# A change to a kernel

A Trainium2 kernel in raw Bass. Each change is traced through the code before it is run; then its result is given, and at the end why.

## The inputs

From the reference program:

~~~python
kernel_name = 'mk_vit_tower_d1_tok_img1024_r4_73d1cf'
~~~

The reference program's inputs, by name, type and shape:

~~~text
x: float32 [16, 3, 256, 256]
L0_tok_scharr: float32 [2, 1, 3, 3]
L0_attn_w_qkv: float32 [3072, 256]
L0_attn_w_out: float32 [256, 1024]
L0_ffn_sim_matrix: float32 [256, 16]
L0_ffn_gates: float32 [16]
L0_ffn_q_proj: float32 [16, 256, 128]
L0_ffn_k_proj: float32 [16, 256, 128]
L0_ffn_v_proj: float32 [16, 256, 128]
L0_ffn_o_proj: float32 [16, 128, 256]
~~~

## The kernel

This version passes the check below. Parts that the changes do not touch are left out, as marked.

~~~python
from contextlib import ExitStack
import numpy as np
import concourse.bass as bass
from concourse import mybir
F32 = mybir.dt.float32
F32R = mybir.dt.float32r
U32 = mybir.dt.uint32
ALU = mybir.AluOpType
ACT = mybir.ActivationFunctionType
AX_X = mybir.AxisListType.X
P = 128
IMAGES, CHANNELS, ROWS, COLS = 16, 3, 256, 256
TT = ROWS // P
CT = COLS // P
HEADS, HEAD_DIM, WINDOW = 16, 64, 64
HALF = HEAD_DIM // 2
PAIRS = HEADS // 2
GROUPS = HEADS // 4
# ... lines 19 to 24 stand in the diff
LN_EPS, RMS_EPS = 1e-5, 1e-6
MASKED = -1e9
EXCLUDED = 1e29
EXPERTS, EXPERT_DIM = 16, 128
EXPERT_COLS = 3 * EXPERT_DIM
SCORE_SCALE = float(EXPERT_DIM) ** -0.5
def positive(eng, sem, count):
    if isinstance(count, int) and count <= 0:
        return
    eng.wait_ge(sem, count)
def shape_constants():
    freq = 1.0 / np.float32(10000.0) ** (np.arange(0, HEAD_DIM, 2, dtype=np.float32) / np.float32(HEAD_DIM))
    angle = np.outer(np.arange(ROWS, dtype=np.float32), freq.astype(np.float32)).astype(np.float32)
    cos, sin = np.cos(angle).T, np.sin(angle).T
    cos, sin = np.tile(cos, (4, 1)), np.tile(sin, (4, 1))
    rope_k = np.stack([cos, -sin, sin], 1).astype(np.float32)
    rope_q = (rope_k * np.float32(HEAD_DIM ** -0.5)).astype(np.float32)
    mask = np.full((P, BLOCKS, KEYS), MASKED, np.float32)
# ... lines 43 to 46 left out
                q = WINDOW * b + r
                if q >= key and q - key <= WINDOW:
                    mask[r, b, c] = mask[WINDOW + r, b, c] = 0.0
    row = np.zeros((P, 3, P), np.float32)
    for dy in range(3):
        for m in range(P):
# ... lines 53 to 61 stand in the diff
def key_of(block, column):
    if block == 0:
        return column
    if block % 2:
        return WINDOW * (block - 1) + column
    return WINDOW * block + column if column < WINDOW else WINDOW * (block - 1) + column - WINDOW
def reversed_halves(ap):
    (part, (step, two), inner) = ap.ap
    return bass.AP(tensor=ap.tensor, offset=ap.offset + step, ap=[list(part), [-step, two], list(inner)])
def build(nc, x, scharr, scharr_last, w_qkv, w_out, sim, gates, w_moe, w_moe_out, rope, mask, row, edge, identity, numbers, out,
          stop_after_a=False):
    with ExitStack() as ctx:
        def sem(name):
            return ctx.enter_context(nc.semaphore(name))
        def sb(name, shape, dt=F32, scope=ctx):
            return scope.enter_context(nc.sbuf_tensor(name, shape, dt))
        bank = [ctx.enter_context(nc.psum_tensor(f"bank{i}", [P, 512], F32)) for i in range(8)]
        h_all = sb("h_all", [P, IMAGES * TT, COLS])
# ... lines 80 to 82 left out
        a_scope = ctx.enter_context(ExitStack())
        a = lambda name, shape, dt=F32: sb(name, shape, dt, a_scope)
        w_hi = a("w_hi", [P, CT, GROUPS, GROUP_COLS], F32R)
        w_lo = a("w_lo", [P, CT, GROUPS, GROUP_COLS], F32R)
        wo_hi = a("wo_hi", [P, PAIRS, COLS], F32R)
        wo_lo = a("wo_lo", [P, PAIRS, COLS], F32R)
# ... lines 89 to 102 stand in the diff
        spread = a("spread", [P, TT])
        rstd = a("rstd", [P, TT])
        xn = a("xn", [P, TT, COLS])
        x_hi = a("x_hi", [P, CT, ROWS], F32R)
        x_lo = a("x_lo", [P, CT, ROWS], F32R)
        own_part = a("own_part", [P, 2, 2, ROWS])
        other_part = a("other_part", [P, 2, 2, ROWS])
        rotated = a("rotated", [P, 2, 2, 2, ROWS])
        qk = a("qk", [P, PAIRS, 2, ROWS])
# ... lines 112 to 117 stand in the diff
        inv_total = a("inv_total", [P, 2, BLOCKS])
        prob_t = a("prob_t", [P, 2, BLOCKS, P])
        o_hi = a("o_hi", [P, 2, ROWS], F32R)
        o_lo = a("o_lo", [P, 2, ROWS], F32R)
        scores_bank = bank[0:2]
        q_bank, k_bank = bank[2], bank[3]
        v_bank, o_bank, out_bank, misc_bank = bank[4], bank[5], bank[6], bank[7]
        taps_loaded = sem("taps_loaded")
        const_loaded = sem("const_loaded")
        minus_half_set = sem("minus_half_set")
        borders_zero = sem("borders_zero")
        band_part = sem("band_part")
        band_ready = sem("band_ready")
        raw_loaded = [sem(f"raw_loaded{i}") for i in range(RAW_SLOTS)]
        w_hi_ready = sem("w_hi_ready")
        w_lo_ready = sem("w_lo_ready")
        x_loaded = sem("x_loaded")
# ... lines 135 to 140 stand in the diff
        h_done = sem("h_done")
        stats_done = sem("stats_done")
        moments_done = sem("moments_done")
        spread_done = sem("spread_done")
        rstd_done = sem("rstd_done")
        xn_done = sem("xn_done")
# ... lines 147 to 161 left out
        norm_done = sem("norm_done")
        t_done = sem("t_done")
        pt_evac = sem("pt_evac")
        o_done = sem("o_done")
        o_hi_done = sem("o_hi_done")
        o_lo_done = sem("o_lo_done")
# ... lines 168 to 176 stand in the diff
            if n < CT * GROUPS:
                g, ct = n // CT, n % CT
                return (w_qkv[ct * P:(ct + 1) * P, g, :], slot[:, 0:GROUP_COLS], w_hi[:, ct, g, :], w_lo[:, ct, g, :])
            pair = 2 * (n - CT * GROUPS)
            return (w_out[pair * P:(pair + 2) * P, :].rearrange("(a p) c -> p a c", p=P),
                    slot[:, 0:2 * COLS].rearrange("p (a c) -> p a c", a=2),
                    wo_hi[:, pair:pair + 2, :], wo_lo[:, pair:pair + 2, :])
        def tiles(image):
            return bass.ds(image * TT, TT)
# ... lines 186 to 193 left out
            with eng.Fori(1, IMAGES - 3) as n:
                body(n, True, True, True)
            body(IMAGES - 3, True, True, False)
            body(IMAGES - 2, True, False, False)
            body(IMAGES - 1, False, False, False)
        block = ctx.enter_context(nc.Block())
# ... lines 200 to 211 stand in the diff
                    for half in range(2):
                        to = HEAD_DIM * (j % 2) + HALF * half
                        sp.dma_start(qk[to:to + HALF, 2 * g + j // 2, :, :],
                                     rotated[HALF * j:HALF * (j + 1), g % 2, :, half, :]).then_inc(moved[g], 16)
            def move_values(m, g):
                sp.wait_ge(v_evac, GROUPS * m + g + 1)
                sp.dma_start(v_cross[0:WINDOW, g, :], v[0:WINDOW, g, 1, :]).then_inc(v_crossed[g], 16)
                sp.dma_start(v_cross[WINDOW:P, g, :], v[WINDOW:P, g, 0, :]).then_inc(v_crossed[g], 16)
            def load_chunk(n):
                if n >= RAW_SLOTS:
                    sp.wait_ge(w_hi_ready, n - RAW_SLOTS + 1)
                    sp.wait_ge(w_lo_ready, n - RAW_SLOTS + 1)
                src, slot, _, _ = raw_chunk(n)
                sp.dma_start(slot, src).then_inc(raw_loaded[n % RAW_SLOTS], 16)
            sp.dma_start(taps[:, :, :, :].rearrange("p a b c -> p (a b c)"),
# ... lines 227 to 235 stand in the diff
            load_halo(0)
            load_chunk(2)
            load_chunk(3)
            sp.dma_start(rope_t[:, :, :, :], rope).then_inc(const_loaded, 16)
            sp.dma_start(mask_t[:, :, :], mask).then_inc(const_loaded, 16)
            for n in range(4, CHUNKS):
# ... lines 242 to 246 left out
            def body(n, project, edges, load):
                for g in range(GROUPS):
                    if edges and g == 0:
# ... lines 250 to 253 left out
            bodies_a(sp, body)
            if stop_after_a:
                sp.wait_ge(resid_done, IMAGES)
                sp.dma_start(out.rearrange("b (t p) c -> p (b t) c", p=P), h_all[:, :, :]).then_inc(stored, 16)
                sp.wait_ge(stored, 16)
        @block.gpsimd
        def _(pool):
# ... lines 261 to 269 left out
            def rotate(m, g, which):
                pool.wait_ge(rope_mul, 2 * (GROUPS * m + g) + which + 1)
                if which == 0:
                    if g >= 2:
                        pool.wait_ge(moved[g - 2], 16 * MOVES * (m + 1))
                    else:
                        positive(pool, moved[g + 2], 16 * MOVES * m)
                nc.gpsimd.tensor_tensor(rotated[:, g % 2, which, :, :], own_part[:, which, :, :],
                                        other_part[:, which, :, :], ALU.add).then_inc(rope_add, 1)
            def normalise(n, p):
                pool.wait_ge(recip_done, PAIRS * n + p + 1)
                nc.gpsimd.tensor_tensor(prob[:, p % 2, :, :], prob[:, p % 2, :, :],
                                        inv_total[:, p % 2, :].unsqueeze(2).to_broadcast([P, BLOCKS, KEYS]),
                                        ALU.mult).then_inc(norm_done, 1)
# ... lines 284 to 293 left out
            def body(n, project, edges, load):
                for p in range(PAIRS):
# ... lines 296 to 299 left out
                    if edges and p == 2:
                        add_edges(n + 2)
                    if edges and p == 4:
                        inverse_root(n + 2)
            bodies_a(pool, body)
        @block.scalar
        def _(act):
            def load_image(f):
                positive(act, gray_done, f)
# ... lines 309 to 318 stand in the diff
                    positive(act, h_done, f)
                src = (v_bank, misc_bank)[which]
                nc.scalar.activation(abs_e[:, which, :, :], src[:, :].rearrange("p (t c) -> p t c", t=TT),
                                     ACT.Abs, scale=0.5).then_inc(abs_done, 1)
            def split_x(f):
                act.wait_ge(xt_done, f + 1)
                positive(act, v_done, GROUPS * f)
                nc.scalar.activation(x_hi[:, :, :], misc_bank[:, :].rearrange("p (t c) -> p t c", t=CT),
                                     ACT.Copy).then_inc(x_hi_done, 1)
            def values(m, g):
                act.wait_ge(v_done, GROUPS * m + g + 1)
                positive(act, o_done, PAIRS * (m - 1) + 2 * g + 2)
                nc.scalar.activation(v[:, g, :, :], v_bank[:, :].rearrange("p (t c) -> p t c", t=TT),
                                     ACT.Copy).then_inc(v_evac, 1)
            def exponent(n, p, blocks):
                if blocks[0] == 0:
                    act.wait_ge(max_done, PAIRS * n + p + 1)
                    positive(act, t_done, PAIRS * n + p - 1)
                for b in blocks:
                    last = nc.scalar.activation(prob[:, p % 2, b, :], masked[:, p % 2, b, :], ACT.Exp,
# ... lines 339 to 342 left out
            def transposed(n, p):
                act.wait_ge(t_done, PAIRS * n + p + 1)
                positive(act, o_done, PAIRS * n + p - 1)
                nc.scalar.activation(prob_t[:, p % 2, :, :],
                                     scores_bank[p % 2][:, :].rearrange("p (b c) -> p b c", b=BLOCKS),
                                     ACT.Copy).then_inc(pt_evac, 1)
            def split_o(n, p):
                act.wait_ge(o_done, PAIRS * n + p + 1)
                nc.scalar.activation(o_hi[:, p % 2, :], o_bank[:, (p % 2) * ROWS:(p % 2 + 1) * ROWS],
                                     ACT.Copy).then_inc(o_hi_done, 1)
# ... lines 353 to 358 stand in the diff
                nc.scalar.activation(hi, slot, ACT.Copy).then_inc(w_hi_ready, 1)
                if n == 3:
# ... lines 361 to 366 stand in the diff
            values(0, 0)
            values(0, 1)
# ... lines 369 to 382 stand in the diff
                        edge_size(n + 2, 1)
                        transposed(n, p)
                        split_o(n, p)
                    else:
                        transposed(n, p)
                        if edges and p == PAIRS - 1:
# ... lines 389 to 391 left out
                        if p == PAIRS - 1:
                            split_o(n, p)
                        if following:
                            exponent(n, p + 1, range(2, BLOCKS))
                        if p < PAIRS - 1:
# ... lines 397 to 404 stand in the diff
            def gray_green(f):
                dve.wait_ge(gray_first, f + 1)
                nc.vector.scalar_tensor_tensor(out=gray[:, :, 1:COLS + 1], in0=x_in[:, 1, :, :], scalar=GRAY[1],
                                               in1=gray[:, :, 1:COLS + 1], op0=ALU.mult,
                                               op1=ALU.add).then_inc(gray_second, 1)
            def gray_blue(f):
                dve.wait_ge(gray_second, f + 1)
# ... lines 412 to 417 stand in the diff
                    last = nc.vector.bn_stats(stats[:, t, :], h_all[:, bass.ds(f * TT + t, 1), :])
                last.then_inc(stats_done, 1)
            def layer_moments(f):
                dve.wait_ge(stats_done, f + 1)
                nc.vector.memset(carrier[:, :], 0.0)
# ... lines 423 to 426 left out
                nc.vector.tensor_scalar(spread[:, :], moments[:, :, 1], 1.0 + RMS_EPS, LN_EPS * RMS_EPS,
                                        ALU.mult, ALU.add).then_inc(spread_done, 1)
            def layer_norm(f):
                dve.wait_ge(rstd_done, f + 1)
                positive(dve, xt_done, f)
                for t in range(TT):
                    last = nc.vector.tensor_scalar(xn[:, t:t + 1, :], h_all[:, bass.ds(f * TT + t, 1), :],
                                                   moments[:, t, 0:1], rstd[:, t:t + 1],
                                                   ALU.subtract, ALU.mult)
                last.then_inc(xn_done, 1)
            def split_x(f):
                dve.wait_ge(x_hi_done, f + 1)
                nc.vector.tensor_tensor(x_lo[:, :, :], misc_bank[:, :].rearrange("p (t c) -> p t c", t=CT),
                                        x_hi[:, :, :].bitcast(F32), ALU.subtract).then_inc(x_lo_done, 1)
            def rotate(m, g, which):
                src = (q_bank, k_bank)[which][:, :].rearrange("p (a c) -> p a c", a=2)
                done = 2 * (GROUPS * m + g) + which
                dve.wait_ge(qk_done, done + 1)
                positive(dve, rope_add, done - 1)
                nc.vector.tensor_tensor(own_part[:, which, :, :], src,
                                        rope_t[:, which, 0:1, :].to_broadcast([P, 2, ROWS]), ALU.mult)
                nc.vector.tensor_tensor(other_part[:, which, :, :], reversed_halves(src),
                                        rope_t[:, which, 1:3, :], ALU.mult).then_inc(rope_mul, 1)
            def mask_scores(n, p):
                done = PAIRS * n + p
                dve.wait_ge(s_done, done + 1)
                positive(dve, exp_done, done - 1)
                nc.vector.tensor_tensor(masked[:, p % 2, :, :],
                                        scores_bank[p % 2][:, :].rearrange("p (b c) -> p b c", b=BLOCKS),
                                        mask_t[:, :, :], ALU.add).then_inc(masked_done, 1)
            def row_max(n, p):
                dve.wait_ge(masked_done, PAIRS * n + p + 1)
                nc.vector.tensor_reduce(neg_max[:, p % 2, :], masked[:, p % 2, :, :], AX_X, ALU.max,
                                        negate=True).then_inc(max_done, 1)
            def inverse_total(n, p):
                dve.wait_ge(exp_done, PAIRS * n + p + 1)
                positive(dve, norm_done, PAIRS * n + p - 1)
                nc.vector.reciprocal(inv_total[:, p % 2, :], total[:, p % 2, :]).then_inc(recip_done, 1)
            def split_o(n, p):
                dve.wait_ge(o_hi_done, PAIRS * n + p + 1)
                nc.vector.tensor_tensor(o_lo[:, p % 2, :], o_bank[:, (p % 2) * ROWS:(p % 2 + 1) * ROWS],
                                        o_hi[:, p % 2, :].bitcast(F32), ALU.subtract).then_inc(o_lo_done, 1)
            def residual(n):
                dve.wait_ge(out_done, n + 1)
                nc.vector.tensor_tensor(h_all[:, tiles(n), :], out_bank[:, :].rearrange("p (t c) -> p t c", t=TT),
# ... lines 472 to 481 stand in the diff
                for f in range(2):
                    for dx in range(3):
                        tap = taps[:, f, dy, dx:dx + 1]
                        if dy == 0:
                            last = nc.vector.tensor_scalar(band[:, f, dx, :], row_t[:, 0, :], tap, None, ALU.mult)
                        else:
                            last = nc.vector.scalar_tensor_tensor(
                                out=band[:, f, dx, :], in0=row_t[:, dy, :], scalar=tap, in1=band[:, f, dx, :],
                                op0=ALU.mult, op1=ALU.add)
                last.then_inc(band_part if dy < 2 else band_ready, 1)
                if dy == 0:
# ... lines 493 to 498 stand in the diff
                nc.vector.tensor_tensor(lo, slot, hi.bitcast(F32), ALU.subtract).then_inc(w_lo_ready, 1)
                if n == 3:
                    layer_stats(0)
                    layer_moments(0)
                    gray_green(1)
# ... lines 504 to 509 stand in the diff
            for g in range(GROUPS):
                rotate(0, g, 0)
                if g == 2:
                    layer_stats(1)
                    layer_moments(1)
# ... lines 515 to 520 stand in the diff
                row_max(0, p)
            inverse_total(0, 0)
            def body(n, project, edges, load):
                for p in range(PAIRS):
                    following = project or p < PAIRS - 1
                    if p:
                        split_o(n, p - 1)
                        if following:
                            mask_scores(n, p + 1)
                            row_max(n, p + 1)
                    if project:
# ... lines 532 to 550 stand in the diff
                residual(n)
            bodies_a(dve, body)
# ... lines 553 to 570 stand in the diff
                for ct in range(CT):
                    for t in range(TT):
                        last = nc.tensor.transpose(misc_bank[:, ct * ROWS + t * P:ct * ROWS + (t + 1) * P],
                                                   xn[:, t, ct * P:(ct + 1) * P], ident[:, :])
                last.then_inc(xt_done, 1)
            def three_passes(dst, stationary, moving, terms, **flags):
                passes = [(s, m) for k in range(terms) for s, m in ((0, 0), (0, 1), (1, 0))]
                for i, (s, m) in enumerate(passes):
                    k = i // 3
                    last = nc.tensor.matmul(dst, stationary[s](k), moving[m](k),
                                            start=(i == 0), stop=(i == len(passes) - 1), **flags)
                return last
            def project_qk(m, g, which):
                if g == 0 and which == 0:
                    pe.wait_ge(x_lo_done, m + 1)
                dst = (q_bank, k_bank)[which]
                positive(pe, rope_mul, 2 * (GROUPS * m + g) + which - 1)
                for half in range(2):
                    at = (2 * which + half) * P
                    last = three_passes(
                        dst[:, half * ROWS:(half + 1) * ROWS],
                        [lambda k, w=w: w[:, k, g, at:at + P] for w in (w_hi, w_lo)],
                        [lambda k, t=t: t[:, k, :] for t in (x_hi, x_lo)], CT)
                last.then_inc(qk_done, 1)
            def project_v(m, g, t, edges):
                if t == 0:
                    positive(pe, v_evac, GROUPS * m + g)
                    if edges:
                        pe.wait_ge(abs_done, 2 * (m + 1) + 1)
                at = 4 * P
                last = three_passes(
                    v_bank[:, t * COLS:(t + 1) * COLS],
                    [lambda k, s=s: s[:, k, t * P:(t + 1) * P] for s in (x_hi, x_lo)],
                    [lambda k, w=w: w[:, k, g, at:at + 4 * HEAD_DIM] for w in (w_hi, w_lo)], CT)
                if t == TT - 1:
                    last.then_inc(v_done, 1)
            def scores(n, p):
                pair = p % PAIRS
                for b in range(BLOCKS):
                    for head in range(2):
# ... lines 611 to 614 left out
                        else:
                            own = qk[rows, pair, 1, WINDOW * b:WINDOW * (b + 1)]
                            keys = bass.AP(tensor=own.tensor, offset=own.offset,
                                           ap=[list(own.ap[0]), [-WINDOW, 2], [1, WINDOW]])
# ... lines 619 to 630 left out
            def attend(n, p):
# ... lines 632 to 635 left out
                positive(pe, o_lo_done, PAIRS * n + p)
                pe.wait_ge(pt_evac, PAIRS * n + p + 1)
                for b in range(BLOCKS):
                    for head in range(2):
                        at = HEAD_DIM * (2 * (p % 2) + head)
                        vals = v_cross[:, g, at:at + HEAD_DIM] if b == 2 else v[:, g, b // 2, at:at + HEAD_DIM]
# ... lines 642 to 646 left out
            def project_out(n, p):
                pe.wait_ge(o_lo_done, PAIRS * n + p + 1)
                if p == 0:
                    positive(pe, resid_done, n)
                for t in range(TT):
                    for s, w in ((o_hi, wo_hi), (o_hi, wo_lo), (o_lo, wo_hi)):
                        first = p == 0 and t == 0 and w is wo_hi and s is o_hi
                        last = nc.tensor.matmul(out_bank[:, t * COLS:(t + 1) * COLS],
                                                s[:, p % 2, t * P:(t + 1) * P], w[:, p, :],
# ... lines 656 to 663 stand in the diff
            for g in range(GROUPS):
                pe.wait_ge(w_lo_ready, CT * (g + 1))
                project_qk(0, g, 0)
                project_qk(0, g, 1)
                if g == 0:
                    pe.wait_ge(abs_done, 1)
# ... lines 670 to 678 left out
            def body(n, project, edges, load):
                for p in range(PAIRS):
# ... lines 681 to 683 left out
                    if edges and p == 2:
# ... lines 685 to 692 left out
                    if project and p < PAIRS - 1:
                        project_v(n + 1, g, part, edges and p == 2)
                    if p:
                        project_out(n, p - 1)
                    if edges and p == PAIRS - 2:
# ... lines 698 to 707 left out
        mo_hi = b_("mo_hi", [P, EXPERTS, COLS], F32R)
        mo_lo = b_("mo_lo", [P, EXPERTS, COLS], F32R)
        raw = b_("raw", [P, 2, 4 * COLS])
# ... lines 711 to 721 left out
        m_xn = b_("m_xn", [P, TT, COLS])
# ... lines 723 to 743 left out
        out_part = b_("out_part", [P, 2, TT, COLS])
# ... lines 745 to 782 left out
        shifted = sem("shifted")
# ... lines 784 to 818 left out
        def _(sp):
            sp.wait_ge(resid_done, IMAGES)
            sp.dma_start(sim_t[:, :, :], sim.rearrange("(a p) e -> p a e", p=P)).then_inc(m_const_loaded, 16)
            sp.dma_start(gate_t[:, :], gates.partition_broadcast(P)).then_inc(m_const_loaded, 16)
            sp.dma_start(expert_no[:, :], numbers).then_inc(m_const_loaded, 16)
            for n in range(M_CHUNKS):
                positive(sp, m_hi_ready, m_split_before(n))
                positive(sp, m_lo_ready, m_split_before(n))
                src, slot, _, _ = m_chunk(n)
                sp.dma_start(slot, src).then_inc(m_raw_loaded[m_slot_of[n]], 16)
        @block.gpsimd
        def _(pool):
# ... lines 831 to 842 left out
            def body(b, project, front):
                if front:
                    roots(b + 2)
                positive(pool, stored, 16 * b)
# ... lines 847 to 854 left out
        def _(act):
            def evacuate_x(f):
                act.wait_ge(m_xt_done, f + 1)
                positive(act, logits_done, f)
                positive(act, mx_lo_done, TT * f)
                nc.scalar.activation(m_x[:, :, :], turn_bank[:, :].rearrange("p (a c) -> p a c", a=CT),
                                     ACT.Copy).then_inc(m_x_done, 1)
            def split_x(f, t):
                positive(act, step_done, STEPS * f - TT + 1 + t)
                if t == 0:
                    act.wait_ge(m_x_done, f + 1)
                nc.scalar.activation(mx_hi[:, :, t * P:(t + 1) * P], m_x[:, :, t * P:(t + 1) * P],
                                     ACT.Copy).then_inc(mx_hi_done, 1)
# ... lines 868 to 870 left out
            def high_part(n):
                act.wait_ge(m_raw_loaded[m_slot_of[n]], 16 * m_loads(n))
                _, slot, hi, _ = m_chunk(n)
                nc.scalar.activation(hi, slot, ACT.Copy).then_inc(m_hi_ready, 1)
# ... lines 875 to 893 left out
            def body(b, project, front):
                act.wait_ge(qk_turned, b + 1)
                positive(act, m_scores, b)
                nc.scalar.activation(qkt[:, :, :], turn_bank[:, :].rearrange("p (a c) -> p a c", a=2),
                                     ACT.Copy).then_inc(qkt_done, 1)
                act.wait_ge(m_bias_done, b + 1)
                positive(act, m_turned, b)
# ... lines 901 to 906 left out
                nc.scalar.activation(m_prob_t[:, :, :], attn_bank[:, :].rearrange("p (a c) -> p a c", a=TT),
                                     ACT.Copy).then_inc(m_prob_t_done, 1)
# ... lines 909 to 911 left out
                positive(act, down_done, DOWNS * b)
                nc.scalar.activation(mo_t_hi[:, :], attn_bank[:, 0:ROWS], ACT.Copy).then_inc(mo_hi_done, 1)
# ... lines 914 to 919 left out
        def _(dve):
            def statistics(f, step):
                if step == 0:
                    for t in range(TT):
                        last = nc.vector.bn_stats(m_stats[:, t, :], h_all[:, bass.ds(f * TT + t, 1), :])
                    last.then_inc(norm_step, 1)
                if step == 1:
                    dve.wait_ge(norm_step, 4 * f + 1)
                    positive(dve, m_rnorm_done, f)
# ... lines 929 to 936 left out
            def layer_norm(f, step):
                if step == 0:
                    dve.wait_ge(m_rstd_done, f + 1)
                    nc.vector.tensor_tensor(m_square[:, :], m_rstd[:, :], m_rstd[:, :], ALU.mult).then_inc(norm_step, 1)
                    positive(dve, m_xt_done, f)
                    for t in range(TT):
                        last = nc.vector.tensor_scalar(m_xn[:, t:t + 1, :], h_all[:, bass.ds(f * TT + t, 1), :],
                                                       m_moments[:, t, 0:1], m_rstd[:, t:t + 1],
                                                       ALU.subtract, ALU.mult)
                    last.then_inc(m_xn_done, 1)
                if step == 1:
                    dve.wait_ge(norm_step, 4 * f + 3)
                    nc.vector.tensor_tensor(m_square[:, :], m_square[:, :], m_moments[:, :, 1], ALU.mult)\
                        .then_inc(norm_step, 1)
                if step == 2:
                    dve.wait_ge(norm_step, 4 * f + 4)
                    nc.vector.tensor_scalar(m_square[:, :], m_square[:, :], float(COLS), 1e-24, ALU.mult, ALU.max)\
                        .then_inc(m_square_done, 1)
            def split_x(f, t):
                dve.wait_ge(mx_hi_done, TT * f + t + 1)
                nc.vector.tensor_tensor(mx_lo[:, :, t * P:(t + 1) * P], m_x[:, :, t * P:(t + 1) * P],
                                        mx_hi[:, :, t * P:(t + 1) * P].bitcast(F32), ALU.subtract)\
                    .then_inc(mx_lo_done, 1)
            ROUTER_STEPS, ROUTER_PIECES = 12, 14
            def router(f, piece):
# ... lines 962 to 964 left out
                if piece == 0:
                    dve.wait_ge(logits_done, f + 1)
                    dve.wait_ge(m_rnorm_done, f + 1)
                    for t in range(TT):
                        last = nc.vector.scalar_tensor_tensor(
                            out=logit[:, t, :], in0=logit_ps[:, t, :], scalar=m_rnorm[:, t:t + 1],
                            in1=gate_t[:, :], op0=ALU.mult, op1=ALU.subtract)
# ... lines 972 to 1005 left out
                if piece == 6:
                    after(8)
                    for t in range(TT):
                        last = nc.vector.scalar_tensor_tensor(
                            out=active[:, t, :], in0=fallback[:, t, :], scalar=idle[:, t:t + 1],
                            in1=active[:, t, :], op0=ALU.mult, op1=ALU.max)
                    last.then_inc(router_step, 1)
                if piece == 7:
                    after(9)
                    nc.vector.tensor_scalar(fallback[:, :, :], active[:, :, :], 1.0, EXCLUDED, ALU.subtract,
                                            ALU.mult).then_inc(router_step, 1)
# ... lines 1017 to 1024 left out
                if piece == 10:
                    after(12)
                    nc.vector.tensor_tensor(gated[:, :, :], gated[:, :, :],
                                            row_stat[:, :].unsqueeze(2).to_broadcast([P, TT, EXPERTS]),
                                            ALU.subtract).then_inc(router_in, 1)
# ... lines 1030 to 1035 left out
                if piece == 13:
                    dve.wait_ge(share_step, 3 * f + 2)
                    nc.vector.tensor_tensor(share[:, 2, :, :], active[:, :, :],
                                            idle[:, :].unsqueeze(2).to_broadcast([P, TT, EXPERTS]),
                                            ALU.mult).then_inc(share_step, 1)
            def shift_shares(f):
                dve.wait_ge(share_step, 3 * f + 3)
                positive(dve, combined, STEPS * f)
                if not (isinstance(f, int) and f == 0):
                    nc.vector.tensor_copy(share[:, 0, :, :], share[:, 1, :, :]).then_inc(shifted, 1)
                    dve.wait_ge(shifted, 2 * f)
                nc.vector.tensor_copy(share[:, 1, :, :], share[:, 2, :, :]).then_inc(shifted, 1)
                dve.wait_ge(shifted, 2 * f + 1)
            def combine(m, k):
# ... lines 1050 to 1052 left out
                src = chunk_bank[k % 4][:, 0:EXPERT_COLS]
                by = share[:, 1, t, e:e + 1]
                if e == 0:
                    nc.vector.tensor_scalar(part[:, t, :], src, by, None, ALU.mult).then_inc(combined, 1)
                    return
                dve.wait_ge(combined, done - 1)
                if e == EXPERTS - 1:
                    positive(dve, mixed, m)
                nc.vector.scalar_tensor_tensor(out=(qkv if e == EXPERTS - 1 else part)[:, t, :], in0=src, scalar=by,
                                               in1=part[:, t, :], op0=ALU.mult, op1=ALU.add).then_inc(combined, 1)
            def attention_max(b):
# ... lines 1064 to 1067 left out
                nc.vector.tensor_scalar(m_bias[:, 1, :], m_bias[:, 0, :], SCORE_SCALE, None, ALU.mult)\
                    .then_inc(m_bias_done, 1)
            def normalise_shares(b):
# ... lines 1071 to 1073 left out
                nc.vector.tensor_tensor(share_n[:, :, :], share[:, 0, :, :],
                                        m_inv[:, :].unsqueeze(2).to_broadcast([P, TT, EXPERTS]),
                                        ALU.mult).then_inc(share_n_done, 1)
            def split_mixed(b):
                dve.wait_ge(mo_hi_done, b + 1)
                nc.vector.tensor_tensor(mo_t_lo[:, :], attn_bank[:, 0:ROWS], mo_t_hi[:, :].bitcast(F32),
                                        ALU.subtract).then_inc(mo_lo_done, 1)
            def add_down(b, j):
# ... lines 1082 to 1085 left out
                if j < TT:
                    positive(dve, summed, b)
                else:
                    dve.wait_ge(down_step, 2 * DOWNS * b + 2 * (j - TT + 1))
                for i in range(2):
                    e = 2 * (j // TT) + i
                    src = down_bank[j % 2][:, i * COLS:(i + 1) * COLS].unsqueeze(1)
                    if e == 1:
                        ins = nc.vector.tensor_scalar(out_part[:, 1, t:t + 1, :], src, share_n[:, t, e:e + 1], None,
                                                      ALU.mult)
                    else:
                        before = h_all[:, bass.ds(b * TT + t, 1), :] if e == 0 else out_part[:, i, t:t + 1, :]
                        ins = nc.vector.scalar_tensor_tensor(out=out_part[:, i, t:t + 1, :], in0=src,
                                                             scalar=share_n[:, t, e:e + 1], in1=before,
                                                             op0=ALU.mult, op1=ALU.add)
                    ins.then_inc(down_step, 1)
            def low_part(n):
                dve.wait_ge(m_hi_ready, n + 1)
                _, slot, hi, lo = m_chunk(n)
                nc.vector.tensor_tensor(lo, slot, hi.bitcast(F32), ALU.subtract).then_inc(m_lo_ready, 1)
# ... lines 1106 to 1113 left out
            nc.vector.tensor_tensor(sim_sq[:, :, :], sim_t[:, :, :], sim_t[:, :, :], ALU.mult).then_inc(sim_squared, 1)
# ... lines 1115 to 1118 left out
            nc.vector.tensor_tensor(sim_t[:, :, :], sim_t[:, :, :],
                                    sim_sq[:, 0:1, :].to_broadcast([P, CT, EXPERTS]), ALU.mult).then_inc(sim_ready, 1)
# ... lines 1121 to 1149 left out
            def body(b, project, front):
# ... lines 1151 to 1177 left out
                elif project:
                    nc.vector.tensor_copy(share[:, 0, :, :], share[:, 1, :, :]).then_inc(shifted, 1)
                    dve.wait_ge(shifted, 2 * (b + 2))
# ... lines 1181 to 1184 left out
        def _(pe):
            def transpose_x(f):
                pe.wait_ge(m_xn_done, f + 1)
                positive(pe, qkt_done, f - 1)
# ... lines 1189 to 1202 left out
            def expert_step(m, k):
# ... lines 1204 to 1206 left out
                positive(pe, combined, STEPS * m + k - 3)
                if isinstance(m, int) and m == 0 and t == 0:
                    pe.wait_ge(m_lo_ready, e + 1)
                dst = chunk_bank[k % 4][:, 0:EXPERT_COLS]
                n = 0
                for ct in range(CT):
                    for s, w in ((mx_hi, me_hi), (mx_hi, me_lo), (mx_lo, me_hi)):
                        last = nc.tensor.matmul(dst, s[:, ct, t * P:(t + 1) * P], w[:, e, ct, :],
# ... lines 1215 to 1217 left out
            def transpose_qk(b):
                pe.wait_ge(combined, STEPS * (b + 1))
                positive(pe, logits_read, b + 2 if not isinstance(b, int) else min(b + 2, IMAGES))
                for which in range(2):
                    for t in range(TT):
                        last = nc.tensor.transpose(turn_bank[:, which * ROWS + t * P:which * ROWS + (t + 1) * P],
                                                   qkv[:, t, which * P:(which + 1) * P], ident[:, :])
                last.then_inc(qk_turned, 1)
            def token_scores(b):
                pe.wait_ge(qkt_done, b + 1)
                positive(pe, mo_lo_done, b)
# ... lines 1229 to 1245 left out
            def down_step_pair(b, j):
# ... lines 1247 to 1251 left out
                positive(pe, down_step, 2 * DOWNS * b + 2 * j - 2)
                for i, (s, w) in enumerate(((mo_t_hi, mo_hi), (mo_t_hi, mo_lo), (mo_t_lo, mo_hi))):
# ... lines 1254 to 1291 left out
def layouts(x, scharr, w_qkv, w_out, sim, gates, q_proj, k_proj, v_proj, o_proj):
    inner = HEADS * HEAD_DIM
    halves = [w_qkv[k * inner:(k + 1) * inner].reshape(GROUPS, 4, 2, HALF, COLS).transpose(4, 0, 2, 1, 3)
              .reshape(COLS, GROUPS, 4 * HEAD_DIM) for k in range(2)]
    values = w_qkv[2 * inner:].reshape(GROUPS, 4 * HEAD_DIM, COLS).transpose(2, 0, 1)
    experts = np.concatenate([q_proj, k_proj, v_proj], axis=2)
    return {
        "x": x,
        "scharr": scharr,
        "scharr_last": np.ascontiguousarray(scharr[:, 0].transpose(1, 2, 0)),
        "w_qkv": np.ascontiguousarray(np.concatenate(halves + [values], axis=2)),
        "w_out": np.ascontiguousarray(w_out.T),
        "sim": sim,
        "gates": gates,
        "w_moe": np.ascontiguousarray(experts.reshape(EXPERTS, CT, P, EXPERT_COLS).transpose(2, 0, 1, 3)),
        "w_moe_out": np.ascontiguousarray(o_proj.transpose(1, 0, 2)),
    }
def kernel(x, L0_tok_scharr, L0_attn_w_qkv, L0_attn_w_out, L0_ffn_sim_matrix, L0_ffn_gates, L0_ffn_q_proj,
# ... lines 1310 to 1312 left out
    given = [np.asarray(a) for a in (x, L0_tok_scharr, L0_attn_w_qkv, L0_attn_w_out, L0_ffn_sim_matrix, L0_ffn_gates,
# ... lines 1314 to 1318 left out
    out = nc.dram_tensor("out", (IMAGES, ROWS, COLS), F32, kind="ExternalOutput").ap()
    build(nc, **args, out=out)
    ran = run_bass_kernel_spmd(nc, [{f"in_{name}": np.ascontiguousarray(a) for name, a in arrays.items()}],
                               core_ids=[0])
    return ran.results[0]["out"]
~~~

## The check

Each version is built for the chip and then run in the instruction-level simulator with its race detector on. The run must end, and the outputs must be finite and agree with the reference within bounds. A version can fail by a data race, a semaphore race, a deadlock, NaN or inf, wrong values, a read of memory that it has not written, or a refusal by the build. The simulator fills memory that was never written with NaN and refuses most reads of bytes that still belong to an earlier tile.

## Change 1, to the kernel above

~~~diff
--- before.py
+++ after.py
@@ -19,6 +19,8 @@
 BLOCKS = ROWS // WINDOW
 KEYS = 2 * WINDOW
 GROUP_COLS = 3 * 4 * HEAD_DIM
+HALO_AT = (0, 32, 64)
+HALO_ROWS = HALO_AT[-1] + 6
 RAW_SLOTS = 5
 MOVES = 8
 GRAY = (0.2989, 0.587, 0.114)
@@ -53,9 +55,10 @@
             k = m + dy - 1
             if 0 <= k < P:
                 row[k, dy, m] = 1.0
-    edge = np.zeros((6, P), np.float32)
-    edge[0:3, P - 1] = 1.0
-    edge[3:6, 0] = 1.0
+    edge = np.zeros((HALO_ROWS, P), np.float32)
+    for at in HALO_AT:
+        edge[at:at + 3, P - 1] = 1.0
+        edge[at + 3:at + 6, 0] = 1.0
     return {"rope": np.stack([rope_q, rope_k], 1).reshape(P, 2, 3, ROWS), "mask": mask, "row": row,
             "edge": edge, "identity": np.eye(P, dtype=np.float32),
             "numbers": np.tile(np.arange(EXPERTS, dtype=np.float32), (P, 1))}
@@ -89,14 +92,19 @@
         rope_t = a("rope_t", [P, 2, 3, ROWS])
         mask_t = a("mask_t", [P, BLOCKS, KEYS])
         row_t = a("row_t", [P, 3, P])
-        edge_t = a("edge_t", [6, P])
+        edge_t = a("edge_t", [HALO_ROWS, P])
         taps = a("taps", [P, 2, 3, 3])
-        edge_taps = a("edge_taps", [6, 2])
-        band = a("band", [P, 2, 3, P])
-        edge_band = a("edge_band", [6, 2, P])
+        edge_taps = a("edge_taps", [HALO_ROWS, 2])
+        band_hi = a("band_hi", [P, 2, 3, P], F32R)
+        band_lo = a("band_lo", [P, 2, 3, P], F32R)
+        edge_band = a("edge_band", [HALO_ROWS, 2, P])
+        edge_high = a("edge_high", [HALO_ROWS, 2, P], F32R)
+        edge_stack = a("edge_stack", [HALO_ROWS, 2, P], F32R)
         x_in = a("x_in", [P, CHANNELS, TT, COLS])
         gray = a("gray", [P, TT, COLS + 2])
-        halo = a("halo", [6, TT, COLS])
+        gray_hi = a("gray_hi", [P, TT, COLS + 2], F32R)
+        gray_lo = a("gray_lo", [P, TT, COLS + 2], F32R)
+        halo = a("halo", [HALO_ROWS, TT, COLS], F32R)
         abs_e = a("abs_e", [P, 2, TT, COLS])
         stats = a("stats", [P, TT, 6])
         moments = a("moments", [P, TT, 2])
@@ -112,6 +120,8 @@
         v = a("v", [P, GROUPS, TT, 4 * HEAD_DIM])
         v_cross = a("v_cross", [P, GROUPS, 4 * HEAD_DIM])
         masked = a("masked", [P, 2, BLOCKS, KEYS])
+        band = masked[:, :, :, :].rearrange("p a b c -> p (a b c)")[:, 0:6 * P]\
+            .rearrange("p (f d m) -> p f d m", f=2, d=3)
         neg_max = a("neg_max", [P, 2, BLOCKS])
         prob = a("prob", [P, 2, BLOCKS, KEYS])
         total = a("total", [P, 2, BLOCKS])
@@ -135,6 +145,10 @@
         gray_first = sem("gray_first")
         gray_second = sem("gray_second")
         gray_done = sem("gray_done")
+        gray_hi_done = sem("gray_hi_done")
+        gray_lo_done = sem("gray_lo_done")
+        band_hi_done = sem("band_hi_done")
+        edge_part = sem("edge_part")
         halo_loaded = sem("halo_loaded")
         conv_done = sem("conv_done")
         abs_done = sem("abs_done")
@@ -168,9 +182,10 @@
         out_done = sem("out_done")
         resid_done = sem("resid_done")
         stored = sem("stored")
-        TAPS, CONSTS = 5, 3
+        TAPS, CONSTS = 9, 3
         CHUNKS = CT * GROUPS + PAIRS // 2
         qk_space = qk[:, :, :, :].rearrange("p a b c -> p (a b c)")
+        HALO_DMAS = 2 * len(HALO_AT)
         raw_slot = [qk_space[:, i * GROUP_COLS:(i + 1) * GROUP_COLS] for i in range(RAW_SLOTS)]
         def raw_chunk(n):
             slot = raw_slot[n % RAW_SLOTS]
@@ -200,12 +215,14 @@
         @block.sync
         def _(sp):
             def load_halo(f):
-                sp.wait_ge(gray_done, f + 1)
+                sp.wait_ge(gray_lo_done, f + 1)
                 positive(sp, conv_done, 2 * f)
-                for k, (p, t) in enumerate(((0, 1), (P - 1, 0))):
-                    src = gray[p:p + 1, t, 0:COLS]
-                    shifted = bass.AP(tensor=src.tensor, offset=src.offset, ap=[list(src.ap[0]), [1, 3], [1, COLS]])
-                    sp.dma_start(halo[3 * k:3 * k + 3, k, :], shifted).then_inc(halo_loaded, 16)
+                for at, gray_part in zip(HALO_AT, (gray_hi, gray_lo, gray_hi)):
+                    for k, (p, t) in enumerate(((0, 1), (P - 1, 0))):
+                        src = gray_part[p:p + 1, t, 0:COLS].bitcast(F32)
+                        shifted = bass.AP(tensor=src.tensor, offset=src.offset,
+                                          ap=[list(src.ap[0]), [1, 3], [1, COLS]])
+                        sp.dma_start(halo[at + 3 * k:at + 3 * k + 3, k, :].bitcast(F32), shifted).then_inc(halo_loaded, 16)
             def move_rotated(m, g):
                 sp.wait_ge(rope_add, 2 * (GROUPS * m + g) + 2)
                 for j in range(4):
@@ -227,9 +244,11 @@
                          scharr.rearrange("a o b c -> (a o b c)").partition_broadcast(P)).then_inc(taps_loaded, 16)
             sp.dma_start(row_t[:, :, :], row).then_inc(taps_loaded, 16)
             sp.dma_start(edge_t[:, :], edge).then_inc(taps_loaded, 16)
-            for k, dy in enumerate((2, 0)):
-                sp.dma_start(edge_taps[3 * k:3 * k + 3, :],
-                             scharr_last[dy, :, :]).then_inc(taps_loaded, 16)
+            sp.wait_ge(borders_zero, 1)
+            for at in HALO_AT:
+                for k, dy in enumerate((2, 0)):
+                    sp.dma_start(edge_taps[at + 3 * k:at + 3 * k + 3, :],
+                                 scharr_last[dy, :, :]).then_inc(taps_loaded, 16)
             load_chunk(0)
             load_chunk(1)
             sp.dma_start(ident[:, :], identity).then_inc(const_loaded, 16)
@@ -309,10 +328,14 @@
                 act.dma_start(x_in[:, :, :, :], x[f].rearrange("c (t p) w -> p c t w", p=P)).then_inc(x_loaded, 16)
             def gray_red(f):
                 act.wait_ge(x_loaded, 16 * (f + 1))
-                positive(act, conv_done, 2 * f)
-                positive(act, halo_loaded, 32 * f)
+                positive(act, gray_lo_done, f)
                 nc.scalar.activation(gray[:, :, 1:COLS + 1], x_in[:, 0, :, :], ACT.Copy,
                                      scale=GRAY[0]).then_inc(gray_first, 1)
+            def gray_high(f):
+                act.wait_ge(gray_done, f + 1)
+                positive(act, conv_done, 2 * f)
+                positive(act, halo_loaded, 16 * HALO_DMAS * f)
+                nc.scalar.activation(gray_hi[:, :, :], gray[:, :, :], ACT.Copy).then_inc(gray_hi_done, 1)
             def edge_size(f, which):
                 act.wait_ge(conv_done, 2 * f + which + 1)
                 if which == 0:
@@ -353,6 +376,9 @@
             act.dma_start(x_in[:, :, :, :], x[0].rearrange("c (t p) w -> p c t w", p=P)).then_inc(x_loaded, 16)
             gray_red(0)
             load_image(1)
+            act.wait_ge(band_ready, 1)
+            nc.scalar.activation(band_hi[:, :, :, :], band, ACT.Copy).then_inc(band_hi_done, 1)
+            gray_high(0)
             for n in range(CHUNKS):
                 act.wait_ge(raw_loaded[n % RAW_SLOTS], 16 * (n // RAW_SLOTS + 1))
                 _, slot, hi, _ = raw_chunk(n)
@@ -361,6 +387,8 @@
                     edge_size(0, 0)
                     edge_size(0, 1)
                     gray_red(1)
+                if n == 5:
+                    gray_high(1)
                 if n == 7:
                     load_image(2)
                     split_x(0)
@@ -369,14 +397,13 @@
             edge_size(1, 0)
             edge_size(1, 1)
             values(0, 2)
+            gray_red(2)
             values(0, 3)
             split_x(1)
             exponent(0, 0, range(BLOCKS))
             def body(n, project, edges, load):
                 for p in range(PAIRS):
                     following = project or p < PAIRS - 1
-                    if edges and p == 0:
-                        gray_red(n + 2)
                     if edges and p == 2:
                         exponent(n, p + 1, range(BLOCKS))
                         edge_size(n + 2, 0)
@@ -397,8 +424,12 @@
                             split_o(n, p)
                     if project and p % 2:
                         values(n + 1, p // 2)
+                    if edges and p == 0:
+                        gray_high(n + 2)
                     if load and p == 2:
                         load_image(n + 3)
+                    if load and p == 4:
+                        gray_red(n + 3)
             bodies_a(act, body)
         @block.vector
         def _(dve):
@@ -412,6 +443,10 @@
                 nc.vector.scalar_tensor_tensor(out=gray[:, :, 1:COLS + 1], in0=x_in[:, 2, :, :], scalar=GRAY[2],
                                                in1=gray[:, :, 1:COLS + 1], op0=ALU.mult,
                                                op1=ALU.add).then_inc(gray_done, 1)
+            def gray_low(f):
+                dve.wait_ge(gray_hi_done, f + 1)
+                nc.vector.tensor_tensor(gray_lo[:, :, :], gray[:, :, :], gray_hi[:, :, :].bitcast(F32),
+                                        ALU.subtract).then_inc(gray_lo_done, 1)
             def layer_stats(f):
                 dve.wait_ge(h_done, f + 1)
                 for t in range(TT):
@@ -472,10 +507,12 @@
                                         h_all[:, tiles(n), :], ALU.add).then_inc(resid_done, 1)
             nc.vector.memset(gray[:, :, 0:1], 0.0)
             nc.vector.memset(gray[:, :, COLS + 1:COLS + 2], 0.0)
-            nc.vector.memset(halo[:, :, :], 0.0).then_inc(borders_zero, 1)
+            nc.vector.memset(edge_taps[:, :], 0.0)
+            nc.vector.memset(halo[:, :, :].bitcast(F32), 0.0).then_inc(borders_zero, 1)
             dve.wait_ge(taps_loaded, 16 * TAPS)
             for f in range(2):
-                nc.vector.tensor_scalar(edge_band[:, f, :], edge_t[:, :], edge_taps[:, f:f + 1], None, ALU.mult)
+                last = nc.vector.tensor_scalar(edge_band[:, f, :], edge_t[:, :], edge_taps[:, f:f + 1], None, ALU.mult)
+            last.then_inc(edge_part, 1)
             for dy in range(3):
                 if dy:
                     dve.wait_ge(band_part, dy)
@@ -493,6 +530,16 @@
                     gray_green(0)
                 if dy == 1:
                     gray_blue(0)
+            dve.wait_ge(edge_part, 1)
+            nc.vector.tensor_copy(edge_high[:, :, :], edge_band[:, :, :]).then_inc(edge_part, 1)
+            dve.wait_ge(band_hi_done, 1)
+            nc.vector.tensor_tensor(band_lo[:, :, :, :], band, band_hi[:, :, :, :].bitcast(F32), ALU.subtract)
+            gray_low(0)
+            dve.wait_ge(edge_part, 2)
+            low = HALO_AT[2]
+            nc.vector.tensor_copy(edge_stack[0:low, :, :], edge_high[0:low, :, :].bitcast(F32))
+            nc.vector.tensor_tensor(edge_stack[low:, :, :], edge_band[low:, :, :],
+                                    edge_high[low:, :, :].bitcast(F32), ALU.subtract).then_inc(edge_part, 1)
             for n in range(CHUNKS):
                 dve.wait_ge(w_hi_ready, n + 1)
                 _, slot, hi, lo = raw_chunk(n)
@@ -504,6 +551,7 @@
                     gray_blue(1)
                 if n == 5:
                     layer_norm(0)
+                    gray_low(1)
                 if n == 7:
                     split_x(0)
             dve.wait_ge(const_loaded, 16 * CONSTS)
@@ -515,6 +563,7 @@
                 rotate(0, g, 1)
                 if g == 2:
                     layer_norm(1)
+            gray_green(2)
             split_x(1)
             for p in range(2):
                 mask_scores(0, p)
@@ -532,19 +581,22 @@
                         rotate(n + 1, p // 2, p % 2)
                     if edges and p == PAIRS - 1:
                         split_x(n + 2)
+                    if edges and p == 0:
+                        gray_blue(n + 2)
+                    if edges and p == 1:
+                        gray_low(n + 2)
+                    if p == PAIRS - 1:
+                        split_o(n, p)
                     if following:
                         inverse_total(n, p + 1)
-                    if edges and p == 0:
-                        gray_green(n + 2)
-                    if edges and p == 1:
-                        gray_blue(n + 2)
+                    if load and p == 6:
+                        gray_green(n + 3)
                     if edges and p == 3:
                         layer_stats(n + 2)
                     if edges and p == 4:
                         layer_moments(n + 2)
                     if edges and p == 5:
                         layer_norm(n + 2)
-                split_o(n, PAIRS - 1)
                 if project:
                     mask_scores(n, PAIRS + 1)
                     row_max(n, PAIRS + 1)
@@ -553,18 +605,19 @@
         @block.tensor
         def _(pe):
             def convolve(f, values_before):
-                pe.wait_ge(gray_done, f + 1)
+                pe.wait_ge(gray_lo_done, f + 1)
                 positive(pe, x_lo_done, f)
                 for which in range(2):
                     dst = (v_bank, misc_bank)[which]
                     if which == 0:
                         positive(pe, v_evac, values_before)
                     for dx in range(3):
-                        nc.tensor.matmul(dst[:, :], band[:, which, dx, :], gray[:, :, dx:dx + COLS],
-                                         start=(dx == 0), stop=False)
-                pe.wait_ge(halo_loaded, 32 * (f + 1))
+                        for w, g in ((band_hi, gray_hi), (band_hi, gray_lo), (band_lo, gray_hi)):
+                            nc.tensor.matmul(dst[:, :], w[:, which, dx, :], g[:, :, dx:dx + COLS],
+                                             start=(dx == 0 and w is band_hi and g is gray_hi), stop=False)
+                pe.wait_ge(halo_loaded, 16 * HALO_DMAS * (f + 1))
                 for which in range(2):
-                    nc.tensor.matmul((v_bank, misc_bank)[which][:, :], edge_band[:, which, :], halo[:, :, :],
+                    nc.tensor.matmul((v_bank, misc_bank)[which][:, :], edge_stack[:, which, :], halo[:, :, :],
                                      start=False, stop=True).then_inc(conv_done, 1)
             def transpose_x(f):
                 pe.wait_ge(xn_done, f + 1)
@@ -656,8 +709,7 @@
                                                 start=first, stop=(p == PAIRS - 1), skip_group_check=True)
                 if p == PAIRS - 1:
                     last.then_inc(out_done, 1)
-            pe.wait_ge(borders_zero, 1)
-            pe.wait_ge(band_ready, 1)
+            pe.wait_ge(edge_part, 3)
             convolve(0, 0)
             pe.wait_ge(const_loaded, 16 * CONSTS)
             transpose_x(0)
~~~

### Trace

1. Hunks in order.
- Constants `HALO_AT = (0, 32, 64)`, `HALO_ROWS = 70`; `edge` grows to 70 rows.
- SBUF: `edge_t`, `edge_taps`, `edge_band` and `halo` go to 70 rows; `band_hi/lo`, `edge_high`, `edge_stack`, `gray_hi/lo` are new; `band` becomes a view of `masked`.
- Semaphores `gray_hi_done`, `gray_lo_done`, `band_hi_done`, `edge_part`; `TAPS` 5 to 9; `HALO_DMAS` = 6.
- SP: `load_halo` from `gray_hi/lo`, and tap loads after `borders_zero`.
- ACT: `gray_red` waits, new `gray_high`, moved calls.
- DVE: `gray_low`, setup splits, moved gray calls, moved `split_o`.
- PE: `convolve` in three passes, `halo` matmul on 70 rows.

2. Space. Per partition, new bytes: `band_hi` 2·3·128·4 = 3072 and `band_lo` 3072, less `band` 3072; `edge_high` and `edge_stack` 1024 each; `gray_hi/lo` 2·258·4 = 2064 each, 4128 together. Net is 9248 bytes.
Can the total be formed? `h_all` 32768; `w_hi/lo` 2·4·768·4 = 24576 each; `wo_hi/lo` 8192 each; `rope_t` 6144; `mask_t` 2048 (BLOCKS=4, KEYS=128); `row_t` 1536; `edge_t` 512; `x_in` 6144; `gray` 2064; `halo` 2048; `abs_e` 4096; `xn`, `x_hi`, `x_lo` 2048 each; `own_part` and `other_part` 4096 each; `rotated` 8192; `qk` 16384; `v` 8192; `v_cross` 4096; `masked` 4096; `prob` 4096; `prob_t` 4096; `o_hi/lo` 2048 each; `edge_band` 1024; the new 10272.
Running sum: 32768+49152 = 81920; +16384 = 98304; +6144+2048+1536+512 = 108544; +6144+2064+2048+4096 = 122896; +6144 = 129040; +16384 = 145424; +16384 = 161808; +8192+4096 = 174096; +4096·3 = 186384; +4096 = 190480; +1024+10272 = 201776. The limit is about 208 KiB = 212992. Small items and the three elided lines at 80 to 82 (identity, 512 bytes likely) add little. Roughly 11 KB remain, so space closes.

3. Does the `band` view fit and is it safe? 6·128 = 768 of `masked`'s 1024 floats, and the split into f=2, d=3, m=128 is a legal stride pattern. `masked` is first written by `mask_scores(0,0)` on DVE. The last readers of `band` are ACT's `band_hi` copy and DVE's `band_lo`. DVE waits `band_hi_done` before `band_lo`, so ACT's read is ordered. The `band_lo` read and the later write are both on DVE; between them `mask_scores(0,0)` waits `s_done`, which follows PE's convolve, which waits `edge_part` 3, incremented after `band_lo` on the same strict queue. That orders it.

4. Setup on SP. `sp.wait_ge(borders_zero, 1)` covers the memset of `edge_taps`: the increment rides on the later `halo` memset on the same in-order DVE queue. Tap loads write rows at..at+6, disjoint from each other. Count: 3 + 6 = 9 = `TAPS`; DVE waits 144. Are edge_taps rows 6 to 31 defined? The memset gives zero. `edge_t` is loaded in full, 70 rows. DMA sources match: `scharr_last[dy]` is [3, 2].
DVE needs `taps_loaded` only after its memsets, so no cycle is formed.

5. Setup on DVE and ACT. `edge_band` written, `edge_part` 1; DVE waits 1, `edge_high` copied as F32R, `edge_part` 2; waits `band_hi_done` 1. ACT waits `band_ready` 1 first, after `gray_red(0)` and `load_image(1)`. `load_image(1)` waits `gray_done` 1, which `gray_blue(0)` supplies at dy==1. `gray_blue(0)` waits `gray_second`, from `gray_green(0)` at dy==0, which waits `gray_first`. All before `band_ready` at dy==2; no cycle.
`gray_high(0)` waits `gray_done` 1; it reads all 258 columns, the borders being zeroed by DVE memsets earlier in DVE order. `gray_low(0)` waits `gray_hi_done` 1. ACT then enters the chunk loop.
`band_lo` reads `band` last written with `band_ready`: DVE observed it through `band_hi_done`, since ACT waited for `band_ready`. `gray_low(0)` reads `gray` likewise through `gray_done`.

6. `edge_stack`. `low = 64`: rows 0 to 63 copied from `edge_high`, rows 64 to 69 get `edge_band - edge_high`. Start partitions are 0 and 64, legal. Halo groups: hi at 0, lo at 32, hi at 64. So the product is high·hi + high·lo + low·hi, the three-pass form. Rows in between have zero `edge_taps` and zero `halo`. `edge_part` 3 rides on the last; the copy precedes it on the in-order engine.
PE waits `edge_part` 3. Does that cover `band_lo` as well? It is earlier on DVE, and by the DVE pipeline the Trainium skill describes, strict FIFO with a drain makes the later completion follow. `band_hi` is transitively covered through DVE's wait. Is the count racy? Increments 1, 2, 3 are all on DVE, in order.

7. `halo` is F32R but zeroed and loaded through a `bitcast(F32)`. The data come from `gray_hi/gray_lo`, already rounded by ACT and DVE; zeros are exact. The builder might check that an F32R matmul operand is written as F32R. The passing code has no printed F32R tensor filled by DMA. The SP `bitcast(F32)` on both sides avoids a casting DMA, which the Trainium skill (DMA page) ties to GpSimd: a float32r destination always casts. So the DMA is legal. The simulator acts on bits, so rounded values pass unaltered. `edge_stack` copy reads a bitcast and writes F32R, which keeps the rounded value.

8. F32R matmul shapes. `g[:, :, dx:dx+COLS]` is [128,2,256] at dx = 0, 1, 2, with element offsets of 4, 8 bytes: aligned to 4 bytes. Output 512 columns is one bank. Is a row stride 258 an issue? The last step is 1. `halo` K=70 from partition 0, output 128 rows. PE K=70 is a plain row count. The old code used the same offset `gray` in F32; the F32R use elsewhere has `rope`-free contiguous operands, even offsets. The Trainium skill does not say that F32R needs an even offset.

9. `load_halo` per image: source `gray_part[p:p+1, t, 0:COLS]`, AP `[part],[1,3],[1,256]` reads columns 0 to 257, inside 258. Image rows: p=0,t=1 is row 128; p=127,t=0 is row 127. The first goes to k=0 with `halo[..., 0, :]`, matched by `edge` column P-1: row 127's lower neighbour is row 128. Correct. Six DMAs of 16 give 96 per image; `gray_high` waits 96·f and PE 96·(f+1). Halo overwrite waits `conv_done` 2f. The first load waits `gray_lo_done` 1, which is after the memset on DVE.
Two images' DMAs never overlap on `halo_loaded`: image f+1's loads wait `conv_done`, which follows the full count.

10. Buffer reuse. `gray_red(f)` waits `gray_lo_done` f: DVE `gray_low(f-1)` read `gray` after `gray_hi_done`, so ACT's own `gray_high(f-1)` is over. `gray_high(f)` waits `conv_done` 2f and 96f, releasing `gray_hi` from PE and SP. `gray_low(f)` overwrites `gray_lo` after `gray_hi_done` f+1, which carries the same waits. `x_in`: `load_image(f)` waits `gray_done` f.

11. Startup order with image 1. ACT at n==3: `edge_size(0,*)`, `gray_red(1)` waiting `gray_lo_done` 1; at n==5 `gray_high(1)` waits `gray_done` 2, from DVE's `gray_blue(1)` near n==3. That waits `gray_second` 2, from `gray_green(1)`, which waits `gray_first` 2, ACT n==3. `gray_high(1)` also waits 96 on `halo_loaded` and `conv_done` 2, both image 0. DVE `gray_low(1)` at n==5 follows `layer_norm(0)`, needing pool's root. After the n==3 calls, ACT n==5 follows only `w_hi` work; raw slot reuse for chunk 5 needs `w_hi_ready` 1 and `w_lo_ready` 1. SP's `load_halo(0)` sits before `load_chunk(2)`: it needs `gray_lo_done` 1, which DVE gives before its chunk loop, and ACT gives `gray_high(0)` before chunk 0. No cycle. SP's later `load_halo(1)` lies in omitted lines 242 to 246; its position was legal for `gray_done(1)` and now needs `gray_lo_done` 2, at DVE n==5. If it sits before the chunks above 5 in SP's loop, could it stall?

12. `gray_low(1)` at DVE n==5 comes after low part 5 and `layer_norm(0)`. Low part 5 needs chunk 5 loaded. The printed `for n in range(4, CHUNKS)` in SP opens the omitted lines, so a conditional `load_halo(1)` at some n may stand inside. Loading n requires `w_lo_ready` n-4. If it stands before `load_chunk(k)` with k≤5, the ring closes; for k≥6 it does not. In the old text `gray_blue(1)` was at n==3 on DVE, so a place at k≤5 was possible but unseen. The diff leaves those lines untouched.

13. Image 2 and steady state. ACT: `gray_red(2)` after `values(0,2)`, waits `x_loaded` 48 (`load_image(2)` at n==7 waits `gray_done` 2) and `gray_lo_done` 2. DVE `gray_green(2)` waits `gray_first` 3, after the rotate loop and `layer_norm(1)`. ACT `values(0,2)` needs `v_done` 3, hence PE, whose `project_qk(0,g)` needs `rope_mul` from DVE, which precedes. `layer_norm(1)` needs image 1 stats, from edge work of ACT before `values(0,2)`. Fine.
Body n=0, p=0: DVE `gray_blue(2)` waits `gray_second` 3; ACT `gray_high(2)` waits `gray_done` 3, at the end of its p=0, with `conv_done` 4 and `halo_loaded` 192, image 1. DVE p=1 `gray_low(2)`; then `inverse_total(n,2)` behind it. ACT's `gray_high` follows p=0's exponent and transposed; those need DVE p=0 `inverse_total`, issued after `gray_blue` which needs only DVE's earlier green. PE `convolve(n+2)` is near p==2, after `gray_low` at p==1.

14. `load` items: ACT p==2 `load_image(3)` waits `gray_done` 3; p==4 `gray_red(3)` waits `gray_lo_done` 3; DVE p==6 `gray_green(3)` waits `gray_first` 4. At n=IMAGES-3=13 load is false, edges true with f=15: `gray_red(15)` came at n=12 (load, n+3=15). Body 0 through 12 load, giving f=3..15. No missing trip; increments stay in order.

15. Moved `split_o(n, 7)`: now inside p=7 before `inverse_total(n, 8)`. It waits `o_hi_done` 8(n+1), from ACT `split_o(n,7)`. In ACT p==7, `transposed(n,7)` and then `split_o`, then `exponent(n,8, range(2,4))`. Before, DVE issued `inverse_total(n,8)` first, waiting `exp_done`, which ACT issues after `split_o`. ACT's `split_o` needs `o_done`, from PE `attend(n,7)`, which needs `pt_evac` and `o_lo_done` 8n+7, from DVE's `split_o(n,6)` at p=7's start. No dependence on `inverse_total(n,8)`, so the new order does not cycle. `normalise(n,7)` uses `recip_done` from p=6.

16. Weighing. Waits, counts and rows agree in the printed lines. The riskiest new access is PE's `edge_stack`/`halo` read over 70 rows, closed by the full memsets, `edge_part` 3 and 96·(f+1). Residual doubts are the unseen place of `load_halo(1)` and a builder view of F32R written through a bitcast. The forecast is a pass.

Verdict before the run: it passes the check (chance of passing: 75 in 100).

### Result

The version passed the check.

## Why change 1 passed

A near version was refused by the build:

~~~text
ValueError: only gpsimd can initiate dmas that cast (dtypes that differ, or float32r to float32r), but attempted to cast in_=AP(tensor=SBTensorHandle(name='gray_hi', shape=VecI64([128, 2, 258]), dtype=dt.float32r, base_partition=0, manual_sbuf_range=None, manual_base_name=None, donated_from=None), offset=258, ap=[[516, 1], [1, 3], [1, 256]], const_val=None, runtime_checks=(), dep_tracking_offset=None) to out=AP(tensor=SBTensorHandle(name='halo', shape=VecI64([70, 2, 256]), dtype=dt.float32r, base_partition=0, manual_sbuf_range=None, manual_base_name=None, donated_from=None), offset=0, ap=[[512, 3], [1, 256]], const_val=None, runtime_checks=(), dep_tracking_offset=None)
[cut]
~~~

From that version to this one:

~~~diff
--- before.py
+++ after.py
@@ -220,8 +220,8 @@
                 for at, gray_part in zip(HALO_AT, (gray_hi, gray_lo, gray_hi)):
                     for k, (p, t) in enumerate(((0, 1), (P - 1, 0))):
-                        src = gray_part[p:p + 1, t, 0:COLS]
+                        src = gray_part[p:p + 1, t, 0:COLS].bitcast(F32)
                         shifted = bass.AP(tensor=src.tensor, offset=src.offset,
                                           ap=[list(src.ap[0]), [1, 3], [1, COLS]])
-                        sp.dma_start(halo[at + 3 * k:at + 3 * k + 3, k, :], shifted).then_inc(halo_loaded, 16)
+                        sp.dma_start(halo[at + 3 * k:at + 3 * k + 3, k, :].bitcast(F32), shifted).then_inc(halo_loaded, 16)
             def move_rotated(m, g):
                 sp.wait_ge(rope_add, 2 * (GROUPS * m + g) + 2)
~~~

The closest call is the halo copy on the SP queue. `halo` and `gray_hi`/`gray_lo` are now `F32R`, and `load_halo` moves rows of one into the other with `sp.dma_start`. The near version issued it without a bitcast, and the build refused: "only gpsimd can initiate dmas that cast (dtypes that differ, or float32r to float32r)", naming `gray_hi` with offset 258 and `halo` with offset 0, the first DMA of the loop. The two lines that differ put `.bitcast(F32)` on the source and on the destination, so both sides are float32 and the DMA is a plain copy. The rule is in the message; the DMA page of the Trainium skill agrees: a float32r source is read as float32, so a float32r destination always casts, and a cast needs GpSimd.

The values stay right because `gray_high` and `gray_low` already wrote F32R data, and the copy moves bits.

Ordering holds by `sp.wait_ge(gray_lo_done, f + 1)`, `positive(sp, conv_done, 2 * f)`, and the 96 per image that `gray_high` and `convolve` count. The rows between the groups are finite through the two memsets before `borders_zero`, which SP awaits before loading `edge_taps`.

The trace in hindsight. Step 7 decided it: it asked whether an SP DMA between F32R buffers casts and closed it with the bitcast on both sides.

Step 6 concludes rightly, but leans on the drain in "strict FIFO with a drain makes the later completion follow". The Vector page says the drain is not a data-visibility fence. What covers `band_lo` for PE is that `edge_part` 3 rides on a later instruction of the same in-order engine.

Step 2's total is false: it enters "the new 10272", but `band_hi`, `band_lo`, `edge_high`, `edge_stack`, `gray_hi` and `gray_lo` come to 12320 bytes, so the sum is 203824 and about 9 KB remain, not 11. It also rests on left-out lines 80 to 82, partly guessed ("512 bytes likely"). Step 13 is false in "those need DVE p=0 `inverse_total`": the one issued after `gray_blue` is `inverse_total(n, 1)`, which itself waits on the `exp_done` of pair 1, while `normalise(n, 0)` needs the earlier `inverse_total(n, 0)`. Steps 11 and 12 left the place of `load_halo(1)` open; the pass settles that it does not stall, and that the builder takes the F32R `halo` written through a bitcast by this memset and these DMAs between SBUF buffers, and the odd-offset F32R operand of step 8. The simulator settles nothing about the chip; not run there.

To carry over. When SBUF buffers become float32r, check every DMA between them on a queue other than GpSimd: give both sides a float32 view, and the data must already be rounded by the engine that wrote it.
